# A change to a kernel

A Trainium2 kernel in raw Bass. Each change is traced through the code before it is run; then its result is given, and at the end why.

## The inputs

From the reference program:

~~~python
kernel_name = 'mk_adj_preln_d2_adj_512_ac8174'
_drawn_inputs = setup_inputs
def setup_inputs(seed: int = 0):
    np.random.seed(seed)
    _w = jnp.asarray
    def _rec_inputs():
        import jax
        import jax.numpy as jnp
        _gk = jax.random.key(seed)
        x = -0.0002928 + 1 * jax.random.normal(jax.random.fold_in(_gk, 1), (3327, 512), jnp.float32)
        _a = jax.random.bernoulli(jax.random.fold_in(_gk, 2), 0.00961827, (3327, 3327))
        _a = jnp.logical_or(_a, jnp.eye(3327, dtype=bool))
        _af = _a.astype(jnp.float32)
        adj = _af
        return x, adj
    x, adj = _rec_inputs()
    def _L0_gnn_setup():
        import jax, jax.numpy as jnp
        import numpy as np
        N = 8192
        F_IN = 512
        F_OUT = 512
        DENSITY = 0.01
        key = jax.random.key(seed)
        k_x, k_adj, k_w, k_b = jax.random.split(key, 4)
        input_features = jax.random.normal(k_x, (N, F_IN), dtype=jnp.float32)
        adj = (jax.random.uniform(k_adj, (N, N)) < DENSITY).astype(jnp.float32)
        idx = jnp.arange(N)
        adj = adj.at[idx, idx].set(1.0)
        W = jax.random.normal(k_w, (F_IN, F_OUT), dtype=jnp.float32) / np.sqrt(F_IN)
        b = jax.random.normal(k_b, (F_OUT,), dtype=jnp.float32) * 0.01
        return {'input_features': input_features, 'adj': adj, 'W': W, 'b': b}
    _L0_gnn_all = _L0_gnn_setup()
    _L0_gnn_in = {k: v for k, v in _L0_gnn_all.items() if k in ('W', 'b', )}
    del _L0_gnn_all
    def _L1_gnn_setup():
        import jax, jax.numpy as jnp
        import numpy as np
        N_HEADS = 4
        N_HIDDEN = 512
        SLOPE = 0.01
        NEG = -1000000000.0
        key = jax.random.key(seed)
        k1, k2, k3, k4 = jax.random.split(key, 4)
        N, F_IN = (8192, 512)
        h = jax.random.normal(k1, (N, F_IN), dtype=jnp.float32)
        W = jax.random.normal(k2, (F_IN, N_HIDDEN * N_HEADS), dtype=jnp.float32) * 0.05
        a = jax.random.normal(k3, (N_HEADS, 2 * N_HIDDEN, 1), dtype=jnp.float32) * 0.05
        adj_mat = jnp.where(jax.random.uniform(k4, (N, N)) < 0.01, 0.0, NEG).astype(jnp.float32)
        return {'h': h, 'adj_mat': adj_mat, 'W': W, 'a': a}
    _L1_gnn_all = _L1_gnn_setup()
    _L1_gnn_in = {k: v for k, v in _L1_gnn_all.items() if k in ('W', 'a', )}
    del _L1_gnn_all
    return {
        "x": x,
        "adj": adj,
        "L0_gnn_W": _L0_gnn_in["W"],
        "L0_gnn_b": _L0_gnn_in["b"],
        "L1_gnn_W": _L1_gnn_in["W"],
        "L1_gnn_a": _L1_gnn_in["a"],
    }
def setup_inputs(seed=0):
    import zlib
    import numpy as np
    out = dict(_drawn_inputs(seed))
    spreads = {}
    factors = {'L0_gnn_b': 6.089, 'L1_gnn_a': 5.031}
    for name, (base, spread) in spreads.items():
        noise = np.random.default_rng([zlib.crc32(name.encode()), seed]).standard_normal(out[name].shape)
        drawn = base * np.exp(spread * noise) if base else spread * noise
        out[name] = jnp.asarray(drawn.astype(out[name].dtype))
    for name, factor in factors.items():
        out[name] = (out[name] * factor).astype(out[name].dtype)
    return out
~~~

## The kernel

This version passes the check below. Parts that the changes do not touch are left out, as marked.

~~~python
import math
from contextlib import ExitStack
import concourse.bass as bass
from concourse import mybir
F32 = mybir.dt.float32
F16 = mybir.dt.float16
ALU = mybir.AluOpType
ACT = mybir.ActivationFunctionType
AX_X = mybir.AxisListType.X
RMAX = bass.bass_isa.ReduceOp.max
N = 3327
P = 128
NT = (N + P - 1) // P
# ... lines 14 to 16 left out
D = 512
KT = D // P
# ... lines 19 to 21 left out
NB = (NP + BW - 1) // BW
# ... lines 23 to 29 left out
ZS = 2.0 ** -27
WS = 2.0 ** 15
SH = 2.0 ** -17
COEF0 = 1.0 / (SH * HS * WS)
RS = 2.0 ** -5
# ... lines 35 to 37 left out
A_RING = 11
A_MORE = 4
# ... lines 40 to 45 left out
def gnn_kernel(nc, x, adjT, W0, b0, W1, a1, out):
# ... lines 47 to 52 left out
    with ExitStack() as ctx:
        def sb(name, size, dt):
            return ctx.enter_context(nc.sbuf_tensor(name, [P, size], dt))
        def sem(name):
            return ctx.enter_context(nc.semaphore(name))
# ... lines 58 to 68 left out
        hid16 = e_reg[:].bitcast(F16).rearrange("p (t s d) -> p t s d", t=NT, s=2)
# ... lines 70 to 77 left out
        w0_16 = w_reg[:, 0:4096].rearrange("p (s k n) -> p s k n", s=2, k=KT)
        w0_raw = w_reg[:, 4096:8192].bitcast(F32)
        ht0 = w_reg[:, 8192:8192 + 3 * 1024].rearrange("p (r s k i) -> p r s k i", r=3, s=2, k=KT)
        b0_16 = w_reg[:, 12288:12288 + D]
        b0_one = w_reg[:, 12288 + D:12288 + D + P]
        hid32 = w_reg[:, 13312:16384].bitcast(F32).rearrange("p (r d) -> p r d", r=3)
        b0_bc = row_reg[:]
# ... lines 85 to 89 left out
        late16 = h_reg[:, 2 * 20 * D:2 * 24 * D].rearrange("p (r u i) -> p r u i", r=A_MORE, u=2)
        a_ring = ([t16[:, r] for r in range(6)] + [l16[:, r] for r in range(4)] + [row16]
                  + [late16[:, r] for r in range(A_MORE)])
# ... lines 93 to 132 left out
        w0sc = sb("w0sc", 1, F32)
# ... lines 134 to 167 left out
        z_ps = ctx.enter_context(nc.psum_tensor("z_ps", [P, KT, 512], F32))
        o_ps = ctx.enter_context(nc.psum_tensor("o_ps", [P, 3, 512], F32))
        c_ps = ctx.enter_context(nc.psum_tensor("c_ps", [P, 512], F32))
        sc_ps = c_ps[:, 0:NT * 4 * H].rearrange("p (t s r) -> p t s r", t=NT, s=2)
        o16 = o_ps[:].bitcast(F16)
# ... lines 173 to 177 left out
        def link(dve, ins):
            steps[0] += 1
            ins.then_inc(dve_step, 1)
# ... lines 181 to 190 left out
            link(dve, nc.vector.reciprocal(y0[:, c], sd[:, c]))
            link(dve, nc.vector.tensor_tensor(y1[:, c], y0[:, c], y0[:, c], ALU.mult))
            link(dve, nc.vector.tensor_tensor(y1[:, c], y1[:, c], ve[:, c], ALU.mult))
            link(dve, nc.vector.tensor_scalar(y1[:, c], y1[:, c], -0.5, 1.5, ALU.mult, ALU.add))
            link(dve, nc.vector.scalar_tensor_tensor(out=rs[:, c], in0=y1[:, c], scalar=HS, in1=y0[:, c],
                                                     op0=ALU.mult, op1=ALU.mult))
            nc.vector.scalar_tensor_tensor(out=nb[:, c], in0=mv3[:, c, 0], scalar=-1.0, in1=rs[:, c],
                                           op0=ALU.mult, op1=ALU.mult).then_inc(s_ln, 1)
        def ln_sqrt(act, t0, t1, group):
            act.wait_ge(s_var, group + 1)
            nc.scalar.activation(sd[:, t0:t1], ve[:, t0:t1], ACT.Sqrt).then_inc(s_sqrt, 1)
# ... lines 202 to 208 stand in the diff
                                                             (L0 + 2, L0 + 3), (L0 + 3, L0 + 4)]
        groups_mx = [(t, min(t + IT, NT)) for t in range(0, NT, IT)]
        tiles1 = [t for t0, t1 in groups1 for t in range(t0, t1)]
        pairs1 = [t // 2 for t in tiles1[::2]]
# ... lines 213 to 219 stand in the diff
            return sum(t1 - t0 for t0, t1 in groups1[:c])
        def o_count(n):
            return sum(width(b) // P for b in order[:n])
        a_slot, a_prev, ring = [], [], [(r, None) for r in range(A_RING)]
        for g in range(NA):
            if g == A_GROW:
                ring = [(A_RING + r, None) for r in range(A_MORE)] + ring
            if g == LAST0:
                ring = [(r, q) for r, q in ring if r != ROW_SLOT]
            slot, prev = ring.pop(0)
# ... lines 230 to 235 stand in the diff
            return o_ps[:, it] if it < 3 else c_ps[:]
        x_in = [sem(f"x_in{c}") for c in range(NG0)]
        w0_in = [sem(f"w0_in{k}") for k in range(KT)]
        b0_in = sem("b0_in")
        s_const = sem("s_const")
        s_ident0 = sem("s_ident0")
        s_bst = sem("s_bst")
        s_mv = sem("s_mv")
        h0_relu = sem("h0_relu")
        s_w0mx = sem("s_w0mx")
        s_lib = sem("s_lib")
        s_w0red = sem("s_w0red")
        s_b0hi = sem("s_b0hi")
        s_b0lo = sem("s_b0lo")
        w0b_ps = sem("w0b_ps")
        s_w0sc = sem("s_w0sc")
        s_w0hi = sem("s_w0hi")
        s_w0lo = sem("s_w0lo")
        tp_ps = sem("tp_ps")
        ht_hi = sem("ht_hi")
        ht_lo = sem("ht_lo")
        hid_ps = sem("hid_ps")
        hid_sum = sem("hid_sum")
        hid_hi = sem("hid_hi")
        hid_lo = sem("hid_lo")
# ... lines 261 to 318 left out
        def load_c(sp, b, h):
            W = width(b)
            sp.dma_start(c_bc[:, h, 0:W], c_dram[h, bass.ds(b * BW, W)].partition_broadcast(P)
                         ).then_inc(c_in[h], 16)
        def load_max(sp, b):
            W = width(b)
            sp.dma_start(max_bc[:, 0:W], max_dram[bass.ds(b * BW, W)].partition_broadcast(P)).then_inc(mb_in, 16)
        def load_e(sp, b, p):
            W = width(b)
# ... lines 328 to 331 left out
            sp.dma_start(out_acc[:, 0:n], x1_t[:, bass.ds(b * IT, n), :]).then_inc(x1_in, 16)
        LOAD0 = PAIRS + 3
        CHUNK0 = PAIRS + 6
        RELOAD0 = CHUNK0 + 2 * KT * H + 4
        SPLIT_STEP = 4
        LN1_AT = [math.ceil(5 + 1.9 * m) for m in range(NT - 1)]
        LATE_SPLIT = PAIRS - IT // 2
        EARLY_N = 4
        early_max = [FULL, 0, 1, 2]
        late_max = [3, 4, 5]
# ... lines 342 to 348 stand in the diff
            return i // 2 if i < NT - 2 else PAIRS - 1 + i - (NT - 2)
        out_st = sem("out_st")
        e_here = sem("e_here")
        e_sub = sem("e_sub")
        e_ready = sem("e_ready")
        t1_ready = sem("t1_ready")
        p_ready = sem("p_ready")
        acc_done = sem("acc_done")
        hi_ready = sem("hi_ready")
        lo_ready = sem("lo_ready")
# ... lines 359 to 397 left out
        def exp_e(act, b, p):
            W = width(b)
# ... lines 400 to 402 left out
        def subtract_max(dve, b, p):
            W = width(b)
# ... lines 405 to 445 left out
        def layer2_gpsimd(pool):
# ... lines 447 to 451 left out
            def add_halves(b, h):
                W = width(b)
# ... lines 454 to 467 left out
        def layer2_scalar(act, c_first, c_rows, high1_one):
            def t1(b, h, p):
                W = width(b)
                g = (b * H + h) * PAIRS + p
                row = c_bc[:, h, 0:W]
                if isinstance(b, int) and b == 0 and h == 0 and isinstance(p, int):
                    if p == 0:
                        act.wait_ge(cb_ps, 1)
                        act.wait_ge(s_vvp, 2)
                        row = o_ps[:, 1]
                    elif p == 1:
                        act.wait_ge(c0_sb, 1)
                elif isinstance(p, int) and p == 0:
                    act.wait_ge(c_in[h], (b + (h > 0)) * 16)
                act.wait_ge(acc_done, g + 1)
                for u in range(2):
                    nc.scalar.activation(t_ring[:, g % T_RING, u, 0:W], row, ACT.Relu,
                                         bias=vv4[:, 2, h, bass.ds(p * 2 + u, 1)],
                                         scale=vv4[:, 1, h, bass.ds(p * 2 + u, 1)]).then_inc(t1_ready, 1)
            def step(b, h, p, after=None):
                W = width(b)
# ... lines 489 to 496 left out
                nc.scalar.activation(hl_ring[:, g % HL_RING, 0, :, 0:W], t_ring[:, g % T_RING, :, 0:W],
                                     ACT.Copy).then_inc(hi_ready, 1)
            def evacuate(b, h):
                W = width(b)
                q = b * H + h
                act.wait_ge(o_done, o_before(b, h) + 1)
                for k in range(KT):
# ... lines 504 to 507 left out
                    nc.scalar.activation(z16[:, 0, k, 0:W], z_ps[:, k, 0:W], ACT.Copy,
                                         scale=ZS).then_inc(z_hi, 1)
                act.wait_ge(acc_sum, q + 1)
                nc.scalar.activation(acc16[:, h % 2, 0, 0:W], p_acc[:, h % 2, 0, 0:W], ACT.Copy,
                                     scale=RS).then_inc(acc_hi, 1)
# ... lines 513 to 530 left out
            for u in range(2):
                act.wait_ge(p_ready, u + 1)
                nc.scalar.activation(hl_ring[:, 0, 0, u], t_ring[:, 0, u],
                                     ACT.Copy).then_inc(f_hi if u == 0 else hi_ready, 1)
# ... lines 535 to 544 left out
        def layer2_vector(dve, split1_one):
            def lo_part(b, h, p):
                W = width(b)
# ... lines 548 to 551 left out
            def accumulate(b, h, p):
                W = width(b)
# ... lines 554 to 563 left out
            def step(b, h, p, before=None, lone=False):
                W = width(b)
# ... lines 566 to 583 left out
            def evacuate_z(b, h):
                W = width(b)
                q = b * H + h
                for k in range(KT):
                    dve.wait_ge(z_hi, q * KT + k + 1)
                    nc.vector.scalar_tensor_tensor(out=z16[:, 1, k, 0:W], in0=z_ps[:, k, 0:W], scalar=ZS,
# ... lines 590 to 595 left out
            def row_factors(b, h):
# ... lines 597 to 599 left out
                nc.vector.reciprocal(rinv[:, 0:n], c_ps[:, 0:n]).then_inc(rinv_done, 1)
# ... lines 601 to 606 left out
            def add_out(b, h, its):
                n = width(b) // P
                for it in its:
# ... lines 610 to 613 left out
                    nc.vector.scalar_tensor_tensor(out=out_acc[:, it], in0=o_ps[:, it % 3],
# ... lines 615 to 663 left out
        def layer2_tensor(pe):
            def pair(b, h, p, first=False, last=False, before=None):
                W = width(b)
# ... lines 667 to 669 left out
                for k in range(KT):
                    if before is not None:
                        pe.wait_ge(z_lo, before * KT + k + 1)
                    for u in range(2):
                        hk = [h16[:, bass.ds(p * 2 + u, 1), s, k * P:(k + 1) * P].rearrange("p o i -> p (o i)")
                              for s in range(2)]
                        for n, (hs, ps) in enumerate(((0, 0), (0, 1), (1, 0))):
                            mm = nc.tensor.matmul(z_ps[:, k, 0:W], hk[hs], hl_ring[:, r, ps, u, 0:W],
                                                  start=first and u == 0 and n == 0,
                                                  stop=last and u == 1 and n == 2)
                    if k == KT - 1:
                        mm.then_inc(hl_free, 1)
                    elif last:
                        mm.then_inc(z_bank, 1)
            def row_sums(b, h):
# ... lines 685 to 687 left out
                for it in range(width(b) // P):
                    for s in range(2):
                        mm = nc.tensor.matmul(c_ps[:, it:it + 1], acc16[:, h % 2, s, it * P:(it + 1) * P],
                                              ones16[:], start=s == 0, stop=s == 1)
                mm.then_inc(rs_ps, 1)
            def project(b, h):
                W = width(b)
# ... lines 695 to 697 left out
                for it in range(n):
                    pe.wait_ge(o_out, o_before(b, h) + 2 + (it >= 3))
                    for k in range(KT):
                        for m, (zs, ws) in enumerate(((0, 0), (0, 1), (1, 0))):
                            mm = nc.tensor.matmul(o_ps[:, it % 3], z16[:, zs, k, it * P:(it + 1) * P],
                                                  w16[:, k, h, ws], start=k == 0 and m == 0,
                                                  stop=k == KT - 1 and m == 2)
                    mm.then_inc(o_done, 1)
# ... lines 706 to 719 left out
            for u in range(2):
# ... lines 721 to 724 left out
                for k in range(KT):
                    for n, (hs, ps) in enumerate(((0, 0), (0, 1), (1, 0))):
                        mm = nc.tensor.matmul(z_ps[:, k], h16[:, u, hs, k * P:(k + 1) * P], hl_ring[:, 0, ps, u],
                                              start=u == 0 and n == 0, stop=False)
            mm.then_inc(hl_free, 1)
# ... lines 730 to 734 left out
        with nc.Block() as block:
            @block.sync
            def _(sp):
                def load_x(c):
                    t0, t1 = groups0[c]
                    sp.dma_start(xs[:, t0:t1], x_t[:, t0:t1, :]).then_inc(x_in[c], 16)
                def load_adj(g):
                    n, p = divmod(g, PAIRS)
                    W = width(order[n])
                    if g >= ADJ_RING:
                        sp.wait_ge(adj_done, g - ADJ_RING + 1)
                    sp.dma_start(adj_ring[:, g % ADJ_RING, :, 0:W],
                                 adj_t[:, 2 * p:2 * p + 2, order[n] * BW:order[n] * BW + W]
                                 ).then_inc(adj_in[g % ADJ_RING], 16)
                def load_w1(k, dst, landed):
                    sp.dma_start(dst, W1[k * P:(k + 1) * P, :].rearrange("p (h n) -> p h n", h=H)
                                 ).then_inc(landed, 16)
                def load_w0(k):
# ... lines 753 to 763 stand in the diff
                    p = pairs1[j]
                    if j >= 2:
                        sp.wait_ge(st1_split, j - 1)
                    sp.dma_start(ln1_stage[:, j % 2], x_t[:, 2 * p:2 * p + 2, :]).then_inc(xe_in[j], 16)
                def store_early(j):
                    p = pairs1[j]
                    sp.wait_ge(x1_ready, 2 * (j + 1))
                    sp.dma_start(x1_t[:, 2 * p:2 * p + 2, :], ln1_stage[:, j % 2]).then_inc(xe_out[j], 16)
                for g in range(NA):
                    if g == SUM_G - 4:
# ... lines 774 to 782 left out
                    for k in range(KT):
                        if g == LOAD0 + SPLIT_STEP * k:
                            if k == 0:
                                sp.wait_ge(hid_ps, NT)
                                sp.wait_ge(hid_lo, NT)
                                sp.dma_start(a_bc, a1.rearrange("h (q c) o -> (h q) (c o)", q=2)
                                             .partition_broadcast(P)).then_inc(a_in, 16)
# ... lines 790 to 846 left out
            def _(pool):
# ... lines 848 to 858 left out
                nc.gpsimd.memset(b0_one, HS / (P // 2)).then_inc(s_const, 1)
# ... lines 860 to 869 left out
            def _(dve):
                def awork(g):
                    n, p = divmod(g, PAIRS)
                    b, s = order[n], g % ADJ_RING
                    W = width(b)
# ... lines 875 to 892 left out
                def w1_chunk(n):
# ... lines 894 to 900 left out
                    for r in (2 * h, 2 * h + 1):
                        link(dve, nc.vector.tensor_tensor_reduce(
                            out=wa_junk, in0=w_raw[:, k, h], in1=a_bc[:, r], scale=1.0, scalar=0.0,
# ... lines 904 to 924 left out
                def w1_split(k):
                    dve.wait_ge(w_hi, k + 1)
                    nc.vector.scalar_tensor_tensor(out=w16[:, k, :, 1], in0=w_again, scalar=wsc[:, 0:1],
                                                   in1=w16[:, k, :, 0], op0=ALU.mult,
                                                   op1=ALU.subtract).then_inc(w_lo, 1)
                def w0_maximum(k):
                    dve.wait_ge(w0_in[k], 16)
                    nc.vector.tensor_reduce(w0m[:, k:k + 1], w0_raw[:, k * D:(k + 1) * D], AX_X, ALU.max,
                                            apply_absolute_value=True).then_inc(s_w0red, 1)
                def b0_maximum():
# ... lines 935 to 940 stand in the diff
                    dve.wait_ge(w0b_ps, 1)
                    link(dve, nc.vector.tensor_scalar(w0max[:], z_ps[:, 0, 0:1], TINY, None, ALU.max))
                    link(dve, nc.vector.reciprocal(w0sc[:], w0max[:]))
                    nc.vector.tensor_scalar(w0sc[:], w0sc[:], WS, None, ALU.mult).then_inc(s_w0sc, 1)
                def w0_lo(k):
                    dve.wait_ge(s_w0hi, k + 1)
                    nc.vector.scalar_tensor_tensor(out=w0_16[:, 1, k], in0=w0_raw[:, k * D:(k + 1) * D],
                                                   scalar=w0sc[:], in1=w0_16[:, 0, k], op0=ALU.mult,
                                                   op1=ALU.subtract).then_inc(s_w0lo, 1)
                def b0_lo():
                    dve.wait_ge(s_b0hi, 1)
                    nc.vector.scalar_tensor_tensor(out=b0_16[P // 2:P], in0=b0_bc[P // 2:P], scalar=w0sc[P // 2:P],
                                                   in1=b0_16[P // 2:P], op0=ALU.mult,
                                                   op1=ALU.subtract).then_inc(s_b0lo, 1)
                    nc.vector.tensor_scalar(w0coef[:], w0max[:], COEF0, None, ALU.mult)
                def b0_scale():
                    dve.wait_ge(s_b0lo, 1)
                    link(dve, nc.vector.tensor_scalar(b0_bc, b0_bc, w0sc[:], SH * HS, ALU.mult, ALU.mult))
                def stats0(t):
                    for c, (t0, t1) in enumerate(groups0):
                        if t == t0:
                            dve.wait_ge(x_in[c], 16)
                    nc.vector.bn_stats(bst3[:, t], xs[:, t]).then_inc(s_bst, 1)
                def variances0(c):
                    t0, t1 = groups0[c]
                    ln_variances(dve, t0, t1, s_bst, t1, s_mv, t1)
                def scalars0(c):
                    t0, t1 = groups0[c]
                    ln_scalars(dve, t0, t1, c)
                def transposed_lo(t):
                    dve.wait_ge(ht_hi, t + 1)
                    nc.vector.tensor_tensor(ht0[:, t % 3, 1], o_ps[:, t % 2].rearrange("p (k i) -> p k i", k=KT),
                                            ht0[:, t % 3, 0], ALU.subtract).then_inc(ht_lo, 1)
                def hidden_sum(t):
                    dve.wait_ge(hid_ps, t + 1)
# ... lines 976 to 982 stand in the diff
                        ins = nc.vector.tensor_scalar(h, h, valid[:, t:t + 1], None, ALU.mult)
                    ins.then_inc(hid_sum, 1)
# ... lines 985 to 991 stand in the diff
                        nc.vector.tensor_tensor(hid16[:, t, 1], hid32[:, t % 3], hid16[:, t, 0],
                                                ALU.subtract).then_inc(hid_lo, 1)
                def reduce_max(c, i, bank):
                    t0, t1 = groups_mx[c]
                    dve.wait_ge(mt_ps, i + 1)
                    nc.vector.tensor_reduce(rows_mx[:, t0:t1],
                                            bank[:, 0:(t1 - t0) * P].rearrange("p (t i) -> p t i", i=P),
                                            AX_X, ALU.max).then_inc(mt_red, 1)
                nc.vector.memset(credits[:, 6:7], 0.0).then_inc(acc_done, T_RING)
                nc.vector.memset(credits[:, 7:8], 0.0).then_inc(hl_free, HL_RING)
                nc.vector.memset(credits[:, 8:9], 0.0).then_inc(rs_ps, 2)
                nc.vector.memset(credits[:, 9:10], 0.0).then_inc(rs_sb, 1)
                nc.vector.memset(credits[:, 10:11], 0.0).then_inc(o_done, 1)
                nc.vector.memset(credits[:, 11:12], 0.0).then_inc(o_out, 2)
                stats0(0)
                stats0(1)
# ... lines 1008 to 1047 stand in the diff
                def degrees1(t0, t1):
                    c = slice(t0, t1)
                    dve.wait_ge(a_act, 2 * (LAST0 + t1 // 2))
                    link(dve, nc.vector.tensor_reduce(deg[:, c], degp3[:, c], AX_X, ALU.add))
                    if t1 == NT:
                        link(dve, nc.vector.tensor_tensor(deg[:, NT - 1:NT], deg[:, NT - 1:NT], invalid[:], ALU.add))
                    link(dve, nc.vector.reciprocal(rdeg[:, c], deg[:, c]))
                    link(dve, nc.vector.tensor_scalar(rdeg[:, c], rdeg[:, c], w0coef[:], None, ALU.mult))
                def x1_place(i):
                    j = i // 2
                    return ln1_stage[:, j % 2, i % 2] if j < EARLY else x_ring[:, (NA + j - EARLY) % ADJ_RING, i % 2]
# ... lines 1059 to 1099 left out
                def early1(n):
# ... lines 1101 to 1105 left out
                    if n == 2:
                        variances1(0)
                        ln_scalars(dve, *groups1[0], NG0)
# ... lines 1109 to 1117 left out
                    if n == 10:
                        variances1(1)
                        ln_scalars(dve, *groups1[1], NG0 + 1)
                done = 6
                for g in range(done, NA):
# ... lines 1123 to 1133 left out
                    if 0 <= g - MAX_DVE < len(early_max):
                        reduce_max(early_max[g - MAX_DVE], g - MAX_DVE, acc0(1, g - MAX_DVE))
# ... lines 1136 to 1138 left out
                for c, (t0, t1) in enumerate(groups1):
# ... lines 1140 to 1155 left out
                    ln_scalars(dve, t0, t1, NG0 + c)
                    for i, at in enumerate((2, 3, 5)):
                        if c == at:
                            reduce_max(late_max[i], len(early_max) + i, o_ps[:, 2])
# ... lines 1160 to 1185 left out
            def _(act):
                def group0(c):
                    ln_sqrt(act, *groups0[c], c)
                def relu0(t):
                    for c, (t0, t1) in enumerate(groups0):
                        if t == t0:
                            act.wait_ge(s_ln, c + 1)
                    nc.scalar.activation(xs[:, t], xs[:, t], ACT.Relu, bias=nb[:, t:t + 1],
                                         scale=rs[:, t:t + 1]).then_inc(h0_relu, 1)
                def transposed_hi(t):
                    act.wait_ge(tp_ps, t + 1)
                    if t >= 3:
                        act.wait_ge(hid_ps, t - 2)
                    nc.scalar.activation(ht0[:, t % 3, 0], o_ps[:, t % 2].rearrange("p (k i) -> p k i", k=KT),
                                         ACT.Copy).then_inc(ht_hi, 1)
# ... lines 1201 to 1207 stand in the diff
                        nc.scalar.activation(hid16[:, t, 0], hid32[:, t % 3], ACT.Copy).then_inc(hid_hi, 1)
                def degrees(g):
                    n, p = divmod(g, PAIRS)
                    W = width(order[n])
                    Wv = W if order[n] < FULL else W - (NP - N)
                    act.wait_ge(a_ready, g + 1)
                    for u in range(2):
                        if g >= 1:
                            act.wait_ge(a_act, 2 * g + u - 1)
                        nc.scalar.activation(junk[:, u, 0:Wv], a_ring[a_slot[g]][:, u, 0:Wv], ACT.Copy,
                                             accum_out=degp3[:, 2 * p + u, n:n + 1]).then_inc(a_act, 1)
                def evacuate(n):
# ... lines 1220 to 1222 left out
                    for it in range(last + 1):
# ... lines 1224 to 1226 left out
                            act.wait_ge(a_pe, (n + 1) * PAIRS)
                        nc.scalar.activation(xs[:, b * IT + it], acc0(n, it), ACT.Copy).then_inc(o_sb, 1)
                def w1_high(k):
                    act.wait_ge(wr_in[k], 16)
                    nc.scalar.activation(w16[:, k, :, 0], w_again, ACT.Copy, scale=wsc[:, 0:1]).then_inc(w_hi, 1)
                def w0_high(k):
                    act.wait_ge(s_w0sc, 1)
                    nc.scalar.activation(w0_16[:, 0, k], w0_raw[:, k * D:(k + 1) * D], ACT.Copy,
                                         scale=w0sc[:]).then_inc(s_w0hi, 1)
                group0(0)
                relu0(0)
# ... lines 1238 to 1257 stand in the diff
                    t, j = tiles1[i], i // 2
                    if i % 2 == 0 and j >= EARLY:
                        act.wait_ge(st1_split, j - 1)
                    if j < EARLY:
                        act.wait_ge(xe_out[j], 16)
                        x1 = ln1_stage[:, j % 2, i % 2]
                    else:
                        x1 = x_ring[:, (NA + j - EARLY) % ADJ_RING, i % 2]
                    nc.scalar.activation(ln1_stage[:, j % 2, i % 2], x1, ACT.Relu, bias=nb[:, t:t + 1],
                                         scale=rs[:, t:t + 1]).then_inc(st1_ready, 1)
                def high1(j):
# ... lines 1269 to 1273 left out
                    nc.scalar.activation(h[:, :, 0], ln1_stage[:, j % 2], ACT.Copy).then_inc(hi1_done, 1)
                for g in range(NA):
                    if g == SUM_G + 2:
                        ln_sqrt(act, *groups1[0], NG0)
                    if g == NA - 1:
                        ln_sqrt(act, *groups1[1], NG0 + 1)
                    degrees(g)
                    for j in range(2):
                        if g == SUM_G + 3 + j:
                            act.wait_ge(s_ln, NG0 + 1)
# ... lines 1284 to 1292 left out
                def transposed1(i):
# ... lines 1294 to 1298 left out
                    if i < NT - 1:
                        nc.scalar.activation(ht1_16[:, i % 2], o16[:, i % 2].rearrange("p (s k i) -> p s k i", s=2, k=KT),
                                             ACT.Copy).then_inc(tr_sb, 1)
                    else:
                        nc.scalar.activation(ht1[:, i % 2], o_ps[:, i % 2].rearrange("p (k i) -> p k i", k=KT),
                                             ACT.Copy).then_inc(tr_sb, 1)
                def max_rows():
                    act.wait_ge(mr_ps, 1)
                    nc.scalar.activation(max_st[0:NT], o_ps[0:NT, 2, 0:P], ACT.Copy).then_inc(mr_sb, 1)
                def high1_one(u):
# ... lines 1309 to 1312 left out
                    nc.scalar.activation(h[:, 0], ln1_stage[:, (PAIRS - 1) % 2, u], ACT.Copy).then_inc(hi1_done, 1)
                def relus1(c):
                    act.wait_ge(s_ln, NG0 + c + 1)
                def next_sqrt(c):
                    ln_sqrt(act, *groups1[c + 1], NG0 + c + 1)
# ... lines 1318 to 1364 left out
                for q in range(2):
                    nc.scalar.activation(ev4[:, q], dn3, ACT.Exp, scale=wacoef[:, q:q + 1]).then_inc(s_vv, 1)
                act.wait_ge(s_carg, 1)
                nc.scalar.activation(cc3, cc3, ACT.Exp, scale=wacoef[:, 0:1]).then_inc(s_cexp, 1)
                exp_e(act, 0, 1)
                def c_first():
                    act.wait_ge(x1_out[0], 16 * sum((NA + i) % ADJ_RING == 0 for i in range(PAIRS - EARLY)))
                    nc.scalar.activation(c_bc[:, 0], o_ps[:, 1], ACT.Copy).then_inc(c0_sb, 1)
                def c_rows():
                    act.wait_ge(mr_out, 16)
                    act.wait_ge(cr_ps, 1)
                    nc.scalar.activation(c_st[0:H * NT], o_ps[0:H * NT, 0, 0:P], ACT.Copy).then_inc(cr_sb, 1)
                layer2_scalar(act, c_first, c_rows, high1_one)
            @block.tensor
            def _(pe):
                def transpose0(t):
                    pe.wait_ge(h0_relu, t + 1)
                    if t >= 2:
                        pe.wait_ge(ht_lo, t - 1)
                    for k in range(KT):
# ... lines 1385 to 1419 stand in the diff
                def pair(g):
                    n, p = divmod(g, PAIRS)
                    its = width(order[n]) // P
                    pe.wait_ge(a_ready, g + 1)
                    if n == 0:
                        pe.wait_ge(hid_lo, 2 * p + 2)
                    if n >= 2 and p == 0:
                        pe.wait_ge(o_sb, o_count(n - 1))
                    a = a_ring[a_slot[g]]
                    for it in range(its):
                        for u in range(2):
                            for s in range(2):
                                mm = nc.tensor.matmul(acc0(n, it), a[:, u, it * P:(it + 1) * P],
                                                      hid16[:, 2 * p + u, s], start=p == 0 and u == 0 and s == 0,
                                                      stop=p == PAIRS - 1 and u == 1 and s == 1)
                        if it == its - 1:
                            mm.then_inc(a_pe, 1)
                        elif p == PAIRS - 1:
                            mm.then_inc(o_ready, 1)
                def transpose_max(c, bank):
                    t0, t1 = groups_mx[c]
                    for t in range(t0, t1):
                        mm = nc.tensor.transpose(bank[:, (t - t0) * P:(t - t0 + 1) * P],
                                                 adj_max[:, t * P:(t + 1) * P], ident[:])
                    mm.then_inc(mt_ps, 1)
                def max_rows():
                    pe.wait_ge(mt_red, NB)
                    nc.tensor.transpose(o_ps[0:NT, 2, 0:P], rows_mx[:], ident[:]).then_inc(mr_ps, 1)
                def transpose1(i):
# ... lines 1449 to 1453 left out
                    if i < NT - 1:
# ... lines 1455 to 1457 left out
                        for s in range(2):
                            for k in range(KT):
                                mm = nc.tensor.transpose(o16[:, i % 2, (s * KT + k) * P:(s * KT + k + 1) * P],
                                                         h[:, s, k * P:(k + 1) * P], ident16)
                    else:
                        pe.wait_ge(st1_ready, i + 1)
                        for k in range(KT):
                            mm = nc.tensor.transpose(o_ps[:, i % 2, k * P:(k + 1) * P],
                                                     ln1_stage[:, (i // 2) % 2, i % 2, k * P:(k + 1) * P], ident[:])
                    mm.then_inc(tr_ps, 1)
                def scores(i):
# ... lines 1469 to 1473 left out
                    for k in range(KT):
                        if i < NT - 1:
                            for s in range(2):
                                mm = nc.tensor.matmul(c_ps[:, t * 4 * H:(t + 1) * 4 * H], ht1_16[:, i % 2, s, k],
                                                      wa16[:, k].rearrange("p s r -> p (s r)"),
                                                      start=k == 0 and s == 0, stop=k == KT - 1 and s == 1)
                        else:
                            mm = nc.tensor.matmul(c_ps[:, t * 4 * H:t * 4 * H + 2 * H], ht1[:, i % 2, k], wa3[:, k],
                                                  start=k == 0, stop=k == KT - 1)
                    mm.then_inc(sd_ps, 1)
                for g in range(LAST0):
# ... lines 1485 to 1487 left out
                    if g == MAX_PE:
                        pe.wait_ge(mx_fold, EARLY_N)
                        pe.wait_ge(o_sb, o_count(EARLY_N))
                    if 0 <= g - MAX_PE < len(early_max):
                        transpose_max(early_max[g - MAX_PE], acc0(1, g - MAX_PE))
                def late_step(it, p):
# ... lines 1494 to 1496 left out
                    for u in range(2):
                        for s in range(2):
                            mm = nc.tensor.matmul(acc0(NB - 1, it), a[:, u, it * P:(it + 1) * P],
                                                  hid16[:, 2 * p + u, s], start=p == 0 and u == 0 and s == 0,
                                                  stop=p == PAIRS - 1 and u == 1 and s == 1)
                    if it == IT - 1:
                        mm.then_inc(a_pe, 1)
                    elif p == PAIRS - 1:
                        mm.then_inc(o_ready, 1)
                pe.wait_ge(o_sb, o_count(NB - 2))
                for step in range(IT * PAIRS):
                    late_step(*divmod(step, PAIRS))
                    for c, at in zip(late_max, LATE_MAX_AT):
                        if step == at:
# ... lines 1511 to 1514 left out
                            transpose_max(c, o_ps[:, 2])
# ... lines 1516 to 1522 left out
                def keep_clock(n):
                    for i in range(n):
                        nc.tensor.matmul(o_ps[:, 2], h16[:, 0, 0, 0:P], h16[:, 0, 0], start=True, stop=True)
# ... lines 1526 to 1536 left out
                for t in range(IT):
                    mm = nc.tensor.transpose(o_ps[:, 1, t * P:(t + 1) * P], rows_c[:, t:t + 1].broadcast_to((P, P)),
                                             ident[:])
                mm.then_inc(cb_ps, 1)
                nc.tensor.transpose(o_ps[0:H * NT, 0, 0:P], rows_c[:], ident[:]).then_inc(cr_ps, 1)
                keep_clock(11)
                layer2_tensor(pe)
def kernel(x, adj, L0_gnn_W, L0_gnn_b, L1_gnn_W, L1_gnn_a):
# ... lines 1545 to 1551 left out
    arrays = {
# ... lines 1553 to 1555 left out
        "b0_in": np.ascontiguousarray(L0_gnn_b),
# ... lines 1557 to 1566 left out
~~~

## The check

Each version is built for the chip and then run in the instruction-level simulator with its race detector on. The run must end, and the outputs must be finite and agree with the reference within bounds. A version can fail by a data race, a semaphore race, a deadlock, NaN or inf, wrong values, a read of memory that it has not written, or a refusal by the build. The simulator fills memory that was never written with NaN and refuses most reads of bytes that still belong to an earlier tile. The race detector takes semaphore waits and drains, with what follows from them, as order. Queue order serves between TensorE's matmuls and transposes, except in the row-tile case below; on another engine it does not order a compute instruction's write after an earlier compute instruction's read, whatever the distance. It also counts as data races, when nothing orders them, two engines on one PSUM bank and 32-partition quadrant, reads included; two matmuls from different row tiles of one tiling mode into one bank and quadrant; and two Pool instructions in which different Q7 cores both read or both write the same 16 partitions, the cores being counted from each operand's start partition. A wait on an engine's compute instruction covers its earlier compute instructions. Most reads of SBUF or PSUM bytes last written under another tensor's name are refused, padding included.

## Change 1, to the kernel above

~~~diff
--- before.py
+++ after.py
@@ -202,7 +202,7 @@
         order = [FULL] + list(range(FULL))
         NA = NB * PAIRS
         LAST0 = NA - PAIRS
-        groups0 = [(0, 2), (2, 4), (4, 8), (8, 14), (14, 20), (20, NT)]
+        groups0 = [(0, 2), (2, 4), (4, 6), (6, 8), (8, 12), (12, 18), (18, NT)]
         BIAS_PE = 12
         L0 = order[-1] * IT
         groups1 = [(t, t + IT) for t in range(0, L0, IT)] + [(FULL * IT, NT), (L0, L0 + 2),
@@ -213,7 +213,7 @@
         NG0, NG1 = len(groups0), len(groups1)
         EARLY = 4
         def stats_at(t):
-            return 2 + (t - 4) // 2 if t < 20 else t - 10
+            return 2 + t // 2 if t < 20 else t - 8
         def group_at(c):
             return stats_at(groups0[c][1] - 1)
         def tiles_of(c):
@@ -230,6 +230,8 @@
             ring.append((slot, g))
             a_slot.append(slot)
             a_prev.append(prev)
+        def hid_bank(t):
+            return (o_ps[:, 2], c_ps[:], z_ps[:, 2], z_ps[:, 3])[t % 4]
         def acc0(n, it):
             if n % 2 == 0:
                 return z_ps[:, it]
@@ -342,7 +344,7 @@
         LATE_MAX_AT = [4, 17, 27]
         MR_AT = 36
         MAX_PE = EARLY_N * PAIRS + 5
-        MAX_DVE = MAX_PE + A_RING + A_MORE + 2
+        MAX_DVE = MAX_PE + A_RING + A_MORE
         SUM_G = LAST0 + 2
         BACK_G = SUM_G + 8
         def unit(i):
@@ -753,11 +755,10 @@
                     sp.dma_start(w0_raw[:, k * D:(k + 1) * D], W0[k * P:(k + 1) * P, :]).then_inc(w0_in[k], 16)
                 load_x(0)
                 load_w0(0)
-                load_w0(1)
+                sp.dma_start(b0_bc, b0.partition_broadcast(P)).then_inc(b0_in, 16)
+                for k in range(1, KT):
+                    load_w0(k)
                 load_x(1)
-                load_w0(2)
-                load_w0(3)
-                sp.dma_start(b0_bc, b0.partition_broadcast(P)).then_inc(b0_in, 16)
                 for c in range(2, NG0):
                     load_x(c)
                 def load_early(j):
@@ -935,6 +936,7 @@
                     dve.wait_ge(b0_in, 16)
                     nc.vector.tensor_reduce(w0m[:, KT:KT + 1], b0_bc, AX_X, ALU.max,
                                             apply_absolute_value=True).then_inc(s_w0red, 1)
+                def w0_bound():
                     dve.wait_ge(s_w0red, KT + 1)
                     nc.vector.tensor_reduce(w0mx[:], w0m[:], AX_X, ALU.max).then_inc(s_w0mx, 1)
                 def w0_scale():
@@ -976,7 +978,7 @@
                     if t >= BIAS_PE + 3:
                         dve.wait_ge(hid_lo, t - 2)
                     h = hid32[:, t % 3]
-                    ins = nc.vector.scalar_tensor_tensor(out=h, in0=o_ps[:, 2] if t % 2 == 0 else c_ps[:], scalar=SH,
+                    ins = nc.vector.scalar_tensor_tensor(out=h, in0=hid_bank(t), scalar=SH,
                                                          in1=b0_bc, op0=ALU.mult, op1=ALU.add)
                     if t == NT - 1:
                         link(dve, ins)
@@ -985,7 +987,7 @@
                 def hidden_lo(t):
                     dve.wait_ge(hid_hi, t + 1)
                     if t < BIAS_PE:
-                        nc.vector.scalar_tensor_tensor(out=hid16[:, t, 1], in0=o_ps[:, 2] if t % 2 == 0 else c_ps[:],
+                        nc.vector.scalar_tensor_tensor(out=hid16[:, t, 1], in0=hid_bank(t),
                                                        scalar=SH, in1=hid16[:, t, 0], op0=ALU.mult,
                                                        op1=ALU.subtract).then_inc(hid_lo, 1)
                     else:
@@ -1008,40 +1010,55 @@
                 variances0(0)
                 w0_maximum(0)
                 scalars0(0)
-                w0_maximum(1)
-                stats0(2)
-                stats0(3)
-                w0_maximum(2)
-                variances0(1)
-                w0_maximum(3)
-                scalars0(1)
                 b0_maximum()
+                for k in range(1, KT):
+                    w0_maximum(k)
+                w0_bound()
                 transposed_lo(0)
                 w0_scale()
                 transposed_lo(1)
-                for k in range(KT):
+                stats0(2)
+                stats0(3)
+                variances0(1)
+                w0_lo(0)
+                scalars0(1)
+                for k in range(1, KT):
                     w0_lo(k)
                 b0_lo()
+                transposed_lo(2)
+                stats0(4)
+                transposed_lo(3)
+                stats0(5)
+                variances0(2)
+                hidden_lo(0)
+                scalars0(2)
+                stats0(6)
+                hidden_lo(1)
+                stats0(7)
+                variances0(3)
+                transposed_lo(4)
+                scalars0(3)
+                transposed_lo(5)
                 dve.wait_ge(s_const, 6)
-                for i in range(2, NT + 6):
-                    if 2 <= i - 2 < NT:
+                for i in range(6, NT + 6):
+                    if 6 <= i - 2 < NT:
                         transposed_lo(i - 2)
-                    if 0 <= i - 4 < BIAS_PE:
+                    if 2 <= i - 4 < BIAS_PE:
                         hidden_lo(i - 4)
                     if BIAS_PE <= i - 4 < NT:
                         hidden_sum(i - 4)
                     if BIAS_PE <= i - 5 < NT:
                         hidden_lo(i - 5)
-                    for c in range(2, NG0):
+                    for c in range(4, NG0):
                         if i == group_at(c) + 1:
                             scalars0(c)
-                    for t in range(4, NT):
+                    for t in range(8, NT):
                         if i == stats_at(t):
                             stats0(t)
-                    for c in range(2, NG0):
+                    for c in range(4, NG0):
                         if i == group_at(c):
                             variances0(c)
-                    if i == 6:
+                    if i == 8:
                         b0_scale()
                     if i >= NT:
                         awork(i - NT)
@@ -1201,7 +1218,7 @@
                 def hidden_hi(t):
                     if t < BIAS_PE:
                         act.wait_ge(hid_ps, t + 1)
-                        nc.scalar.activation(hid16[:, t, 0], o_ps[:, 2] if t % 2 == 0 else c_ps[:], ACT.Copy,
+                        nc.scalar.activation(hid16[:, t, 0], hid_bank(t), ACT.Copy,
                                              scale=SH).then_inc(hid_hi, 1)
                     else:
                         act.wait_ge(hid_sum, t - BIAS_PE + 1)
@@ -1238,20 +1255,30 @@
                 relu0(1)
                 transposed_hi(0)
                 transposed_hi(1)
+                for k in range(KT):
+                    w0_high(k)
                 group0(1)
+                nc.scalar.activation(b0_16, b0_bc, ACT.Copy, scale=w0sc[:]).then_inc(s_b0hi, 1)
                 relu0(2)
                 relu0(3)
-                for k in range(KT):
-                    w0_high(k)
-                nc.scalar.activation(b0_16, b0_bc, ACT.Copy, scale=w0sc[:]).then_inc(s_b0hi, 1)
-                for i in range(3, NT + 5):
-                    if 2 <= i - 2 < NT:
+                transposed_hi(2)
+                transposed_hi(3)
+                hidden_hi(0)
+                group0(2)
+                hidden_hi(1)
+                relu0(4)
+                relu0(5)
+                group0(3)
+                transposed_hi(4)
+                transposed_hi(5)
+                for i in range(6, NT + 5):
+                    if 6 <= i - 2 < NT:
                         transposed_hi(i - 2)
-                    if 0 <= i - 4 < NT:
+                    if 2 <= i - 4 < NT:
                         hidden_hi(i - 4)
                     if 4 <= i < NT:
                         relu0(i)
-                    for c in range(2, NG0):
+                    for c in range(4, NG0):
                         if i == group_at(c):
                             group0(c)
                 def relu1(i):
@@ -1385,35 +1412,60 @@
                         mm = nc.tensor.transpose(o_ps[:, t % 2, k * P:(k + 1) * P], xs[:, t, k * P:(k + 1) * P],
                                                  ident[:])
                     mm.then_inc(tp_ps, 1)
+                def hidden_bias(t):
+                    nc.tensor.matmul(hid_bank(t), b0_one, b0_16, start=False, stop=True).then_inc(hid_ps, 1)
                 def hidden(t):
                     pe.wait_ge(ht_lo, t + 1)
-                    if 2 <= t < BIAS_PE + 2:
-                        pe.wait_ge(hid_lo, t - 1)
-                    elif t >= BIAS_PE + 2:
-                        pe.wait_ge(hid_sum, t - 1 - BIAS_PE)
-                    bank = o_ps[:, 2] if t % 2 == 0 else c_ps[:]
+                    if 4 <= t < BIAS_PE + 4:
+                        pe.wait_ge(hid_lo, t - 3)
+                    elif t >= BIAS_PE + 4:
+                        pe.wait_ge(hid_sum, t - 3 - BIAS_PE)
                     for k in range(KT):
-                        if t == 0:
-                            pe.wait_ge(s_w0lo, k + 1)
                         for m, (hs, ws) in enumerate(((0, 0), (0, 1), (1, 0))):
-                            mm = nc.tensor.matmul(bank, ht0[:, t % 3, hs, k], w0_16[:, ws, k],
+                            mm = nc.tensor.matmul(hid_bank(t), ht0[:, t % 3, hs, k], w0_16[:, ws, k],
                                                   start=k == 0 and m == 0,
                                                   stop=t >= BIAS_PE and k == KT - 1 and m == 2)
                     if t < BIAS_PE:
-                        if t == 0:
-                            pe.wait_ge(s_b0lo, 1)
-                        mm = nc.tensor.matmul(bank, b0_one, b0_16, start=False, stop=True)
-                    mm.then_inc(hid_ps, 1)
+                        hidden_bias(t)
+                    else:
+                        mm.then_inc(hid_ps, 1)
+                def first_products():
+                    for k in range(KT):
+                        pe.wait_ge(s_w0hi, k + 1)
+                        for t in range(2):
+                            pe.wait_ge(ht_hi, t + 1)
+                            nc.tensor.matmul(hid_bank(t), ht0[:, t, 0, k], w0_16[:, 0, k], start=k == 0, stop=False)
+                    for t in range(2):
+                        pe.wait_ge(ht_lo, t + 1)
+                        for k in range(KT):
+                            nc.tensor.matmul(hid_bank(t), ht0[:, t, 1, k], w0_16[:, 0, k], start=False, stop=False)
+                    for k in range(KT):
+                        pe.wait_ge(s_w0lo, k + 1)
+                        for t in range(2):
+                            nc.tensor.matmul(hid_bank(t), ht0[:, t, 0, k], w0_16[:, 1, k], start=False, stop=False)
+                def wake_clock(n):
+                    for i in range(n):
+                        nc.tensor.matmul(z_ps[:, 1, 0:P], b0_one, b0_one, start=True, stop=True)
                 pe.wait_ge(s_const, 6)
+                wake_clock(60)
                 transpose0(0)
                 transpose0(1)
+                wake_clock(10)
                 pe.wait_ge(s_w0mx, 1)
                 nc.tensor.matmul(z_ps[:, 0, 0:1], ones_m, w0mx[:], start=True, stop=True).then_inc(w0b_ps, 1)
-                hidden(0)
+                wake_clock(16)
+                first_products()
                 transpose0(2)
-                hidden(1)
                 transpose0(3)
-                for t in range(4, NT + 2):
+                pe.wait_ge(s_b0lo, 1)
+                hidden_bias(0)
+                hidden_bias(1)
+                wake_clock(8)
+                hidden(2)
+                hidden(3)
+                transpose0(4)
+                transpose0(5)
+                for t in range(6, NT + 2):
                     hidden(t - 2)
                     if t < NT:
                         transpose0(t)
~~~

### Trace

1. Inventory, in diff order.
   - `groups0` gets seven groups, so `NG0` goes from 6 to 7, and `stats_at` shifts.
   - `hid_bank` rotates the hidden tile over `o_ps[:, 2]`, `c_ps`, `z_ps[:, 2]` and `z_ps[:, 3]`.
   - `MAX_DVE` drops by 2.
   - The SP queue loads `b0_bc` earlier, and all of `W0` before `load_x(1)`.
   - `w0_bound` is split out of `b0_maximum`.
   - `hidden_sum`, `hidden_lo` and `hidden_hi` read `hid_bank(t)`.
   - The DVE and ACT prologues are unrolled through tile 5.
   - PE gains `first_products`, `hidden_bias` and `wake_clock` (bank `z_ps[:, 1]`), and `hidden` waits at distance 4.

2. Sizes. `NT` = (3327+127)//128 = 26 and `NP` is 3328. Pairs of tiles give `PAIRS` = 13. With `BW` = 512, `NB` = 7 and `FULL` = 6, the block `order[0]` = 6 has width 256, which is 2 row tiles. The groups end at 26 and cover each tile once.

3. Does the first adjacency product overwrite a hidden bank still being read? `pair(0)` waits only for `a_ready` and `hid_lo` 2, and `acc0(0, it)` is `z_ps[:, it]`. Its `its` is 2, so it touches z0 and z1 only. The hidden tiles use z2 and z3. Block n=1 uses the `o_ps` banks and `c_ps`, but `pair(12)` has already waited for `hid_lo` 26. Block n=2 uses z0 to z3, later still on the same queue. The narrow first block is what closes this.

4. Reuse of the four hidden banks.
   - `hidden(4)` waits `hid_lo` 1, so `hidden_lo(0)` has read `o_ps[:, 2]`. That one waited `hid_hi` 1, so the ACT read is done too.
   - `hidden(15)` waits `hid_lo` 12, which is tile 11.
   - `hidden(16)` waits `hid_sum` 1, which is tile 12. `hidden(25)` waits `hid_sum` 10, which is tile 21.
   - Tiles 2 and 3 open z2 and z3, which nothing used before.
   - ACT and DVE never share a bank at once, since `hidden_lo` follows `hid_hi`.

5. Accumulation in `first_products`. Tiles 0 and 1 start at k=0 with `start` in separate banks (`o_ps[:, 2]` and `c_ps`). By the Trainium skill's PSUM page, `first_mm` clears only the written bank and quadrants, so interleaving the two groups is safe. The products are hi·hi (4), lo·hi (4) and hi·lo (4), the same three sets as before, then the bias. Waits on `s_w0hi`, `ht_hi`, `ht_lo`, `s_w0lo` and `s_b0lo` precede each operand. The transposes of tiles 2 and 3 in between write `o_ps` banks 0 and 1.

6. `ht0` has three slots. `transposed_hi(3)` waits `hid_ps` 1, which `hidden_bias(0)` raises after all tile 0 products in PE order. `transposed_hi(4)` waits 2 and `transposed_hi(5)` waits 3, from `hidden(2)`. `transposed_lo(t)` follows `ht_hi`, so its slot is free too. For t ≥ `BIAS_PE` the last product raises `hid_ps`, so each tile increments once.

7. `wake_clock` reads `b0_one` on both sides, [128,128] fp16 into 128 fp32 columns of z1. The memset raises `s_const` and PE waits 6. Its remaining increments are left out; the same wait guarded `b0_one` before. No engine reads z1 until `pair(0)` overwrites it with `start`. The DVE read in `w0_scale` is of z0, another bank.

8. Weight scale. `w0_bound` waits `s_w0red` 5: one b0 and four w0 increments. `w0_lo(0)` reads `w0sc` after `s_w0hi` 1, which ACT raises after `s_w0sc`, so the write is covered. The b0 activation on ACT follows the `w0_high` calls, and `b0_lo` waits `s_b0hi`. `b0_scale` waits `s_b0lo`; its first consumer, `hidden_sum(12)`, is at i=16.

9. Prologue deadlock?
   - PE needs `s_w0mx`: DVE reaches it after `scalars0(0)`, which needs only ACT `group0(0)`.
   - DVE `transposed_lo(0)` and `transposed_lo(1)` need ACT's first two evacuations, issued before `w0_high`.
   - `scalars0(1)` needs `group0(1)`, behind `w0_high`, which needs `s_w0sc`, already given. `variances0(1)` precedes it.
   - DVE `transposed_lo(2)` needs PE `transpose0(2)`, behind `s_w0lo` 4, issued earlier on DVE. Relu 2 needs `s_ln` 2, also earlier.
   - `transposed_lo(3)` needs `hid_ps` 1, hence `s_b0lo`, issued earlier.
   - `hidden_lo(0)` needs `hidden_hi(0)`, which stands before `group0(2)` on ACT. `scalars0(2)` then gets its root.
   - `transposed_lo(4)` needs relu 4 (`s_ln` 3 given), `group0(3)` (`variances0(3)` given) and PE past `hidden(3)` (`ht_lo` 4 given).
   - `transposed_lo(5)` needs `hid_ps` 3 and `transpose0(5)` with `ht_lo` 4. Both are available.

10. Steady loop.
    - DVE i=6 does `hidden_lo(2)` and stats 8 and 9. At i=7 it does `hidden_lo(3)`, stats 10 and 11, and `variances0(4)`. At i=8 it does `transposed_lo(6)`, `hidden_lo(4)` and `scalars0(4)`.
    - ACT i=7 ends with `group0(4)`. At i=8 it does `transposed_hi(6)`, `hidden_hi(4)`, then relu 8, which needs `s_ln` 5. No ACT item before relu 8 needs a DVE item after `scalars0(4)`.
    - Group 5: stats end at i=10, scalars are at 11, relu 12 is at 12.
    - Group 6: stats 25 and variances are at i=17, scalars at 18, relu 18 at 18. Before those scalars, `hidden_lo(13)` needs `hid_hi` 14, ACT i=17, earlier.
    - Tile 6 relu waits `s_ln` 4, given. Stats run 0 to 25 in order, so the `s_bst` thresholds t1 hold.
    - At the tail, `hidden_sum(25)` is at i=29 and `hidden_lo(25)` at i=30, within `NT + 6`.

11. `MAX_DVE`. `MAX_PE` = 57 and `MAX_DVE` = 72, with reductions at 72 to 75. They need the PE transposes at 57 to 60, behind `o_sb` for the first four blocks. If the 15-slot rotation holds there, `awork(72)` already needs `pair(57)`. The exact waits inside `awork` and the lines around `pair(g)` are left out. The reads still follow `mt_ps` and happen earlier than before, so bank reuse does not worsen.

12. Loads. `b0_bc` still has its own `b0_in`, each `w0_in[k]` has one increment of 16, and the extra `x_in` semaphore comes from `NG0`. Later ln indices use `NG0 + c`, so they move together. Uses of group numbers in unprinted lines cannot be checked.

13. Weighing. No printed line leaves a race, cycle or unwritten read. The riskiest new access is the hidden tile in z2 and z3 beside the adjacency accumulation. `its = width(order[n]) // P` equal to 2 for n=0, together with `hid_lo` 26 before the next blocks, closes it. Residual risk lies in the omitted lines around `MAX_DVE` and in the semaphore total. The forecast is a pass.

Verdict before the run: it passes the check (chance of passing: 84 in 100).

### Result

The version passed the check.

## Why change 1 passed

A near version deadlocked:

~~~text
DeadlockException: Deadlock detected!
simulate(): machine quiescent with 24 timeline(s) still parked — deadlock:
  core 0 I-10498: parked on SemWait { wait: SyncWait { sync_type: semaphore, id: 132, ant_name: Some("ht_lo"), wait_mode: sem_ge_imm, wait_value: Some(7), wait_reg: None }, receive_overhead_ns: 12 }
  core 0 I-599: parked on SemWait { wait: SyncWait { sync_type: semaphore, id: 158, ant_name: Some("s_wmx"), wait_mode: sem_ge_imm, wait_value: Some(2), wait_reg: None }, receive_overhead_ns: 35 }
[cut]
~~~

From that version to this one:

~~~diff
--- before.py
+++ after.py
@@ -214,5 +214,5 @@
         EARLY = 4
         def stats_at(t):
-            return 2 + (t - 4) // 2 if t < 20 else t - 9
+            return 2 + t // 2 if t < 20 else t - 8
         def group_at(c):
             return stats_at(groups0[c][1] - 1)
~~~

The likeliest break was the hand-unrolled DVE and ACT prologue meeting the loop. The prologue handles groups 0 to 3 and stats of tiles 0 to 7, and both loops then start at i=6. The rest runs only if `stats_at` and `group_at` name trips from 6 on.

Here `return 2 + t // 2 if t < 20 else t - 8` gives tiles 8 and 9 i=6, and tiles 10 and 11 i=7. So `variances0(4)` and `group0(4)` run at 7, and `scalars0(4)` at 8, before relu 8 needs `s_ln` 5.

The near version's `2 + (t - 4) // 2` gives tiles 8 to 11 trips 4 and 5, and group 4 trip 5. Those stats, `variances0(4)` and ACT's `group0(4)` are never issued, while `if i == group_at(c) + 1` still issues `scalars0(4)` at i=6. DVE likely stops there for the missing square root; that wait is left out. `transposed_lo(6)`, due at i=8, is never reached, so PE stays in `hidden(6)` at `pe.wait_ge(ht_lo, t + 1)`: the message's `ht_lo` 7. The `s_wmx` wait is likely a consequence.

The rule comes from the code: an item selected by `i ==` is emitted only if its trip lies in the range. The message shows the resulting hang.

On a chip. No chip run of this version is shown, and a pass in the simulator leaves that open.

The trace in hindsight. The forecast was right. Step 10 decided it: it places stats 8 and 9 at i=6, `variances0(4)` and `group0(4)` at i=7, and `scalars0(4)` at i=8, all inside loops that start at 6. Steps 9 and 10 together close the order of the waits between the engines. Step 13 named banks z2 and z3 as the riskiest access, while the near run broke on the schedule; step 10 had covered that. Steps 7, 11 and 12 rested partly on left-out lines: the remaining `s_const` increments, the waits in `awork` and around `pair(g)`, and unprinted group indices. The pass settles those doubts for the simulator.

To carry over. When a software-pipelined loop's first trips are unrolled and its start raised, compute the schedule function for the first item left to the loop, on each engine. It must not fall before the new start, and its producer and consumer must both still be issued.
